# A change to a kernel

A Trainium2 kernel in raw Bass. Each change is traced through the code before it is run; then its result is given, and at the end why.

## The inputs

From the reference program:

~~~python
kernel_name = 'mk_lm_tower_d2_tok_ids1024_r4_85170c'
~~~

The reference program's inputs, by name, type and shape:

~~~text
x: int32 [8, 1024]
L0_tok_embed_table: float32 [64, 256]
L0_tok_conv_w: float32 [256, 256, 4]
L0_tok_conv_b: float32 [256]
L0_tok_norm_w: float32 [256]
L0_attn_conv_w: float32 [512, 256, 3]
L0_attn_conv_b: float32 [512]
L0_attn_in_w: float32 [512, 512]
L0_attn_in_b: float32 [512]
L0_attn_A_log: float32 [512, 16]
L0_attn_Dskip: float32 [512]
L0_attn_dt_w: float32 [512, 512]
L0_attn_dt_b: float32 [512]
L0_attn_Bp_w: float32 [16, 512]
L0_attn_Bp_b: float32 [16]
L0_attn_Cp_w: float32 [16, 512]
L0_attn_Cp_b: float32 [16]
L0_attn_out_w: float32 [256, 512]
L0_attn_out_b: float32 [256]
L0_ffn_gate_W: float32 [256, 4]
L0_ffn_gate_b: float32 [4]
L0_ffn_W1: float32 [4, 256, 256]
L0_ffn_b1: float32 [4, 256]
L0_ffn_g1: float32 [4, 256]
L0_ffn_be1: float32 [4, 256]
L0_ffn_W2: float32 [4, 256, 256]
L0_ffn_b2: float32 [4, 256]
L0_ffn_g2: float32 [4, 256]
L0_ffn_be2: float32 [4, 256]
L1_attn_W_qkv: float32 [256, 768]
L1_attn_W_o: float32 [256, 256]
L1_ffn_tile_sigs: float32 [8, 32]
L1_ffn_W: float32 [8, 256, 256]
L1_ffn_b: float32 [8, 256]
~~~

## The kernel

This version passes the check below. Parts that the changes do not touch are left out, as marked.

~~~python
from contextlib import ExitStack
import numpy as np
import concourse.bass as bass
from concourse import mybir
ALU = mybir.AluOpType
ACT = mybir.ActivationFunctionType
F32 = mybir.dt.float32
BF16 = mybir.dt.bfloat16
I32 = mybir.dt.int32
AX_X = mybir.AxisListType.X
P = 128
B = 8
S = 1024
D = 256
NT = S // P
DC = D // P
HALF = 512
NH = S // HALF
# ... lines 19 to 23 left out
K3 = 3
NE = 4
HEADS = 16
DH = 16
QUADS = HEADS // 4
TILES = 8
# ... lines 30 to 35 left out
        self.sem, self.per_batch, self.start = sem, per_batch, start
    def at(self, b, n):
        return b * self.per_batch + (n + self.start)
class Chain:
    def __init__(self, eng, signal, base):
        self.eng, self.sem, self.base, self.n = eng, signal.sem, base, 0
# ... lines 42 to 56 left out
MAX_UNITS = by_heads(MAX_GROUPS, 1)
PROB_UNITS = by_heads(PROB_GROUPS, 2)
RAW = len(MAX_UNITS)
UNITS = len(PROB_UNITS)
# ... lines 61 to 63 left out
SLOTS = 2
LAG = SLOTS
# ... lines 66 to 75 left out
LEAD = 2
SORTED = NT + TILES - 1
# ... lines 78 to 84 stand in the diff
def made_before(k, by_pool):
    return sum(made == by_pool for made in BY_POOL[:k])
# ... lines 87 to 95 left out
def turn_plan(g):
    plan = []
    for n in range(UNITS + LAG):
        side = []
# ... lines 100 to 103 left out
        if n == HALF_UNITS + LAG + 1:
            side.append(("y", g, 0))
        if g + 1 < QUADS and n == (RAW - EARLY) // 2 + 1:
            side.append(("rows", g + 1, 0))
        early = 2 * (n - (UNITS + LAG)) + EARLY
        if g + 2 < QUADS and early >= 0:
# ... lines 110 to 121 stand in the diff
    with ExitStack() as ctx:
        def sb(name, shape, dt=F32):
            return ctx.enter_context(nc.sbuf_tensor(name, shape, dt))
        def signal(name, per_batch=0, start=0):
            return Signal(ctx.enter_context(nc.semaphore(name)), per_batch, start)
        ident = sb("ident", [P, P])
# ... lines 128 to 132 left out
        vocab_col = sb("vocab_col", [P, 1])
        norm_w = sb("norm_w", [P, D])
        table = sb("table", [P, 3, 2, 2 * D], BF16)
        rms_eps = sb("rms_eps", [P, 1])
# ... lines 137 to 158 left out
        w_o = sb("w_o", [P, DC, D])
# ... lines 160 to 171 left out
        xn = sb("xn", [P, NT, D])
        xT = sb("xT", [P, DC, S + 2])
        stats = sb("stats", [P, NT, 6])
        mv = sb("mv", [P, NT, 2])
        deviation = sb("deviation", [P, NT])
        rstd = sb("rstd", [P, NT])
# ... lines 178 to 190 left out
        buf_u = sb("buf_u", [P, EC * S])
        buf_delta = sb("buf_delta", [P, EC * S])
        buf_du = sb("buf_du", [P, EC * S])
        buf_y = sb("buf_y", [P, EC * S])
        buf_decay = sb("buf_decay", [P, EC * S])
        buf_scan = sb("buf_scan", [P, 4 * S])
# ... lines 197 to 203 left out
        token_rows = xn[:, :, :].rearrange("p i n -> p (i n)")
# ... lines 205 to 225 left out
        best = buf_y[:, 3456:3456 + NT]
        taken = buf_y[:, 3472:3472 + NT]
        is_best = buf_y[:, 3488:3488 + NT * TILES].rearrange("p (i t) -> p i t", t=TILES)
        pe_full = buf_du[0:PDIM, 0:S]
# ... lines 230 to 242 stand in the diff
        tok_scale = sb("tok_scale", [P, NT])
        u = buf_u[:, :].rearrange("p (c s) -> p c s", c=EC)
        delta = buf_delta[:, :].rearrange("p (c s) -> p c s", c=EC)
        du = buf_du[:, :].rearrange("p (c s) -> p c s", c=EC)
# ... lines 247 to 274 left out
        sorted_h = buf_decay[:, 0:SORTED * D].rearrange("p (j n) -> p j n", n=D)
# ... lines 276 to 286 left out
        sorted_h_dram = nc.dram_tensor("sorted_h_dram", (SORTED * P, D), F32, kind="Internal").ap()
        sorted_out_dram = nc.dram_tensor("sorted_out_dram", (SORTED * P, D), F32, kind="Internal").ap()
        c_dram = nc.dram_tensor("c_rows_dram", (NS, S), F32, kind="Internal").ap()
        qk_dram = nc.dram_tensor("qk_parts", (4, SHIFT, P, S), BF16, kind="Internal").ap()
        ps = ctx.enter_context(nc.psum_tensor("ps", [P, 8, HALF], F32))
# ... lines 292 to 304 left out
        y_bank = ps[:, 6:8, :].rearrange("p r s -> p (r s)")
        def tile_bank(i):
# ... lines 307 to 312 stand in the diff
        table_in = signal("table_in")
        conv_in_sem = signal("conv_in_sem")
# ... lines 315 to 321 left out
        trig_in = signal("trig_in", 16)
        moe_w_in = signal("moe_w_in", 16)
        early_w_in = signal("early_w_in", 16, start=16)
# ... lines 325 to 332 stand in the diff
        sorted_turned = signal("sorted_turned", SORTED)
        sorted_copied = signal("sorted_copied", SORTED)
        sorted_mm = signal("sorted_mm", SORTED)
        sorted_added = signal("sorted_added", SORTED)
# ... lines 337 to 356 stand in the diff
        u_ready = signal("u_ready", EC)
        dt_mm = signal("dt_mm", EC * NH)
# ... lines 359 to 418 left out
        side_read = signal("side_read", len(SIDE))
        max_ready = signal("max_ready", QUADS)
        rows_placed = [signal(f"rows_placed{g}", 16 * 4) for g in range(QUADS)]
        score_mm = signal("score_mm", UNITS * QUADS)
# ... lines 423 to 429 left out
        h_ready = signal("h_ready", NT // 2, start=NT // 2)
        h_sent = signal("h_sent", 16 * NT, start=16 * NT)
# ... lines 432 to 455 left out
        def alone(eng):
            eng.sem_inc(passed.sem, 1)
# ... lines 458 to 460 left out
        def _(sp):
# ... lines 462 to 464 left out
            def place_quad(b, g):
                for r, which in enumerate((Q_PARTS, K_PARTS)):
                    for m, t in enumerate(which):
                        src = qk_dram[2 * (g // 2) + r, t].rearrange("(q j d) s -> q d j s", q=2, j=4)[g % 2]
                        sp.dma_start(stack[g % STACKS][r][DH * m:DH * (m + 1), :, :], src).then_inc(placed[g].sem, 16)
            def place_rows(b, g):
                sp.wait_ge(side_read.sem, side_read.at(b, SIDE["rows", g, 0] + 1))
                for j in range(4):
                    sp.dma_start(stack[g % STACKS][0][STACK:STACK + SHIFT, j, :],
                                 max_rows[SHIFT * j:SHIFT * (j + 1), g % 2, :]).then_inc(rows_placed[g].sem, 16)
# ... lines 475 to 482 left out
            load(conv_loads, conv_in_sem)
            sp.wait_ge(ids_clear.sem, 1)
# ... lines 485 to 491 stand in the diff
                cols = part.shape[-1]
                sp.dma_start(w_sorted[:, first * DC * D:first * DC * D + cols], part).then_inc(w_saved.sem, 16)
            sp.wait_ge(w_saved.sem, 16 * 4)
            sp.wait_ge(prep_mm.sem, PREP_MM)
# ... lines 496 to 502 stand in the diff
                third = SORTED // 3
                for r in range(3):
                    sp.wait_ge(sorted_added.sem, sorted_added.at(b, third * (r + 1)))
                    sp.dma_start(sorted_out_dram[third * P * r:third * P * (r + 1)].rearrange("(j p) n -> p j n", p=P),
                                 sorted_out[:, third * r:third * (r + 1), :]).then_inc(sorted_out_saved.sem, 16)
            def store(b, to):
                sp.wait_ge(gathered.sem, gathered.at(b, 16 * NT))
# ... lines 510 to 516 stand in the diff
                alone(sp)
                sp.wait_ge(bc_split.sem, bc_split.at(b, 1))
                alone(sp)
# ... lines 520 to 561 left out
                place_rows(b, 0)
                place_rows(b, 1)
# ... lines 564 to 576 stand in the diff
            sp.wait_ge(stored.sem, stored.at(B, 16))
        @block.gpsimd
        def _(pool):
            for s in (scan_ready, read_out, y_added, drive_pooled, h_ready, early_w_in,
                      qk_turned, *parts_out, *placed):
                pool.sem_inc(s.sem, s.start)
            pool.memset(ids[:, :, 0:TAPS - 1], -1).then_inc(ids_clear.sem, 1)
            pool.memset(xT[:, :, 0:1], 0.0).then_inc(preset.sem, 1)
            pool.memset(xT[:, :, S + 1:S + 2], 0.0).then_inc(preset.sem, 1)
# ... lines 586 to 588 left out
            pool.memset(rms_eps[:, :], RMS_EPS).then_inc(preset.sem, 1)
# ... lines 590 to 598 left out
            for j in range(SORTED):
                at = slice(j % 4 * DC * D, (j % 4 + 1) * DC * D)
                if j < EARLY_W:
                    dst = w_stream[:, j * DC * D:(j + 1) * DC * D]
                elif j < EARLY_W + 4:
                    dst = mid_w_first[:, at]
                else:
                    dst = end_w_first[j // 2 % 2][:, j % 2 * DC * D:(j % 2 + 1) * DC * D]
# ... lines 607 to 609 left out
            def gather_out(b):
                pool.wait_ge(sorted_out_saved.sem, sorted_out_saved.at(b, 16 * 3))
                alone(pool)
                for i in range(NT):
                    pool.indirect_dma_start(final_h[:, i, :], None, sorted_out_dram,
# ... lines 615 to 625 stand in the diff
                    pool.wait_ge(b_copied.sem, b_copied.at(b, at + 1))
                    pool.wait_ge(scan_ready.sem, scan_ready.at(b, k + 1 - RING))
                    nc.gpsimd.tensor_tensor(drive[k % RING], du[:, SCAN_TILES[k][0], :], b_rows[:, at % 2, :],
                                            ALU.mult).then_inc(drive_pooled.sem, 1)
                def finish_delta(c, part):
                    if part == 0:
                        pool.wait_ge(sp_ln.sem, sp_ln.at(b, c + 1))
                        nc.gpsimd.tensor_tensor(delta[:, c, :], delta[:, c, :], du[:, c, :],
                                                ALU.add).then_inc(delta_ready.sem, 1)
                    else:
                        pool.wait_ge(delta_ready.sem, delta_ready.at(b, c + 1))
                        nc.gpsimd.tensor_tensor(du[:, c, :], delta[:, c, :], u[:, c, :],
                                                ALU.mult).then_inc(du_rest.sem, 1)
# ... lines 639 to 647 left out
                for s in range(STEPS):
                    e, p = s // (NT // 2), s % (NT // 2)
                    tiles = slice(2 * p, 2 * p + 2)
# ... lines 651 to 685 left out
                for i in range(NT):
                    if i % 2 == 0:
                        pool.wait_ge(h_ready.sem, h_ready.at(b, i // 2 + 1))
                        alone(pool)
                    pool.indirect_dma_start(sorted_h_dram,
                                            bass.IndirectOffsetOnAxis(ap=slot[:, i:i + 1], axis=0),
                                            h[:, i, :], None).then_inc(h_sent.sem, 16)
            gather_out(B)
        @block.scalar
        def _(act):
# ... lines 696 to 699 left out
            for n in range(K3 * DC):
                act.wait_ge(prep_mm.sem, RANK_MM + n + 1)
                nc.scalar.activation(conv_in[:, (0, 1, 3)[n // DC], n % DC, :], ps[:, n % 4, :],
# ... lines 703 to 709 stand in the diff
                nc.scalar.activation(dst, src, ACT.Sqrt, bias=eps[:, 0:1], scale=scale).then_inc(done.sem, 1)
            def norm_root(b, norm, p):
                tiles = slice(2 * p, 2 * p + 2)
                act.wait_ge(ln_stats.sem, ln_stats.at(b, norm * NT // 2 + p + 1))
                root(deviation[:, tiles], mv[:, tiles, 1], 1.0, ln_eps, ln_dev)
            def norm_and_turn(b, norm, k, begun=0):
                for kind, p in (("root", 0), ("root", 1), ("root", 2), ("copy", 0), ("root", 3), ("copy", 1),
                                ("copy", 2), ("copy", 3))[begun:]:
                    if kind == "root":
                        norm_root(b, norm, p)
# ... lines 720 to 726 stand in the diff
                if j >= 2:
                    act.wait_ge(sorted_mm.sem, sorted_mm.at(b, j - 1))
                nc.scalar.activation(sorted_T[:, j % 2, :, :],
                                     ps[:, 4 + 2 * (j % 2), 0:D].rearrange("p (c s) -> p c s", c=DC),
# ... lines 731 to 746 stand in the diff
                    if m == 0:
                        act.wait_ge(u_mm.sem, u_mm.at(b, n + 1))
# ... lines 749 to 755 stand in the diff
                    turned += ROUTE_STEPS.get(n, 0)
                    if m == len(MINIMAL) - 1:
# ... lines 758 to 871 left out
                for g in range(QUADS):
                    for k, (i, t0, cols, diag, heads) in enumerate(PROB_UNITS):
                        n = g * UNITS + k
                        act.wait_ge(score_mm.sem, score_mm.at(b, n + 1))
                        if n >= PROBS:
                            act.wait_ge(pv_done.sem, pv_done.at(b, n + 1 - PROBS))
# ... lines 878 to 883 stand in the diff
                            if g > 0:
                                act.wait_ge(side_mm.sem, side_mm.at(b, SIDE["y", g - 1, done] + 1))
# ... lines 886 to 892 stand in the diff
        @block.tensor
        def _(pe):
            mm = nc.tensor.matmul
# ... lines 896 to 926 left out
            pe.wait_ge(prep_act.sem, 2 + K3 * DC)
# ... lines 928 to 932 left out
            def route_step(b, s):
                if s < SORTED:
# ... lines 935 to 937 left out
                    for c in range(DC):
                        last = nc.tensor.transpose(ps[:, 4 + 2 * (s % 2), c * P:(c + 1) * P],
                                                   sorted_x[:, s % 4, c * P:(c + 1) * P], ident[:, :])
                    last.then_inc(sorted_turned.sem, 1)
                if s > 0:
# ... lines 943 to 948 stand in the diff
                        pe.wait_ge(sorted_added.sem, sorted_added.at(b, j - 1))
                    product = ps[:, 5 + 2 * (j % 2), 0:D]
                    mm(product, pick_tile[:, j, :], b_parts[:, :], start=True, stop=False)
                    pe.wait_ge(sorted_copied.sem, sorted_copied.at(b, j + 1))
                    for c in range(DC):
# ... lines 954 to 994 stand in the diff
                        pe.wait_ge(u_sum.sem, u_sum.at(b, n - 3))
                    for c in range(DC):
                        last = mm(ps[:, m, :], conv_in[:, j, c, f * P:(f + 1) * P], differences[:, j, c, :],
# ... lines 998 to 1002 left out
                pe.wait_ge(sorted_added.sem, sorted_added.at(b, SORTED))
# ... lines 1004 to 1064 left out
                for k in range(TILES_IN_SCAN):
# ... lines 1066 to 1069 left out
                    for c, first in ((2, 1), (3, SINGLE // 2)):
                        if first <= k < first + 4:
                            part = k - first
# ... lines 1073 to 1183 left out
                def side_unit(kind, g, k):
                    at = SIDE[kind, g, k]
                    bank = side_bank(at)
# ... lines 1187 to 1203 left out
                    elif kind == "rows":
# ... lines 1205 to 1207 left out
                        row_bank = ps[0:4 * SHIFT, bank, :].bitcast(BF16)
                        for i in range(NT):
# ... lines 1210 to 1215 stand in the diff
                            last = nc.tensor.transpose(ps[:, bank, i * P:(i + 1) * P],
                                                       y_sum[:, k, i * P:(i + 1) * P], ident[:, :])
# ... lines 1218 to 1220 left out
                for g in range(QUADS):
                    q, key = stack[g % STACKS]
                    for n in range(UNITS + LAG):
                        if n < UNITS:
# ... lines 1225 to 1229 left out
                            if g * UNITS + n >= SLOTS:
                                pe.wait_ge(prob_ready.sem, prob_ready.at(b, g * UNITS + n + 1 - SLOTS))
# ... lines 1232 to 1255 left out
                        for unit in PLANS[g][n]:
                            side_unit(*unit)
                for unit in LAST:
# ... lines 1259 to 1268 stand in the diff
                route_step(B, s)
        @block.vector
        def _(dve):
            tt, ts = nc.vector.tensor_tensor, nc.vector.tensor_scalar
# ... lines 1273 to 1355 left out
            src = table_f
            for part in range(3):
                dst = table[:, part, :, :].rearrange("p c n -> p (c n)")
                own.step(nc.vector.tensor_copy(dst, src))
                own.settle()
                if part < 2:
                    own.step(tt(table_r, src, dst, ALU.subtract))
                    own.settle()
                    src = table_r
# ... lines 1365 to 1391 left out
            def layer_norm_phase(b, k, prepare, p):
                if p < NT // 2:
# ... lines 1394 to 1397 left out
                    dve.drain()
                    for i in (2 * p, 2 * p + 1):
                        last = nc.vector.bn_aggr(mv[:, i, :], stats[:, i, :])
                    last.then_inc(ln_stats.sem, 1)
                if p > 0:
                    pair = slice(2 * p - 2, 2 * p)
                    dve.wait_ge(ln_dev.sem, ln_dev.at(b, k * NT // 2 + p))
                    nc.vector.reciprocal(rstd[:, pair], deviation[:, pair]).then_inc(ln_rstd.sem, 1)
                    dve.wait_ge(ln_rstd.sem, ln_rstd.at(b, k * NT // 2 + p))
                    for i in (2 * p - 2, 2 * p - 1):
                        ts(xn[:, i, :], h[:, i, :], mv[:, i, 0:1], rstd[:, i:i + 1], ALU.subtract,
                           ALU.mult).then_inc(ln_norm.sem, 1)
            def layer_norm(b, k, prepare):
# ... lines 1411 to 1432 stand in the diff
                dve.wait_ge(sorted_root.sem, sorted_root.at(b, 1))
                nc.vector.reciprocal(sorted_rstd[:, :], sorted_dev[:, :]).then_inc(sorted_rec.sem, 1)
# ... lines 1435 to 1437 left out
            def finish_sorted(b, j):
                dve.wait_ge(sorted_mm.sem, sorted_mm.at(b, j + 1))
                tt(sorted_out[:, j, :], ps[:, 5 + 2 * (j % 2), 0:D], sorted_h[:, j, :],
                   ALU.add).then_inc(sorted_added.sem, 1)
                if j + 4 < SORTED:
                    normalise_sorted(b, j + 4)
            def add_products(b, n):
# ... lines 1445 to 1449 left out
                if m == 1:
# ... lines 1451 to 1453 left out
                    tt(partial_odd, partial[:, f % 2, :], ps[:, m, :], ALU.subtract).then_inc(u_sum.sem, 1)
                    dve.wait_ge(u_sum.sem, u_sum.at(b, n))
                    tt(partial[:, f % 2, :], partial[:, f % 2, :], ps[:, m, :], ALU.add).then_inc(u_sum.sem, 1)
                elif m == 2:
                    dve.wait_ge(u_sum.sem, u_sum.at(b, n))
                    tt(even, partial[:, f % 2, :], ps[:, m, :], ALU.add).then_inc(u_sum.sem, 1)
                else:
# ... lines 1461 to 1495 stand in the diff
                            finish_sorted(b, s - 1)
                    done += ROUTE_STEPS.get(n, 0)
                dve.drain()
                dve.wait_ge(bc_mm.sem, bc_mm.at(b, 1))
                ts(bc_full, ps[0:NH * 2 * NS, 4, :], bc_b[:, 0:1], None, ALU.add)
                dve.drain()
                nc.vector.tensor_copy(bc_part[:, 0, :], bc_full)
                dve.drain()
                tt(bc_rest, bc_full, bc_part[:, 0, :], ALU.subtract)
                dve.drain()
                nc.vector.tensor_copy(bc_part[:, 1, :], bc_rest)
                dve.drain()
# ... lines 1508 to 1557 left out
                def add_product(made):
                    def add(p):
# ... lines 1560 to 1647 left out
                for n in range(4):
# ... lines 1649 to 1653 left out
                    for r, dst in enumerate((plain, swapped)):
                        bank = 4 * (n % 2) + 2 * r
# ... lines 1656 to 1670 left out
                def side_unit(kind, g, k):
                    at = SIDE[kind, g, k]
                    bank = side_bank(at)
                    dve.wait_ge(side_mm.sem, side_mm.at(b, at + 1))
                    if kind == "raw":
                        i, s0, cols, diag, heads = MAX_UNITS[k]
                        nc.vector.tensor_reduce(part_max[:, i, s0 // HALF, heads[0]:heads[-1] + 1],
                                                raw_view(bank, cols, heads), AX_X, ALU.max)\
# ... lines 1679 to 1684 stand in the diff
                    else:
                        y4 = ps[:, bank, :].rearrange("p (i j d) -> p i j d", i=NT // NH, j=4)
                        nc.vector.reciprocal(den_rec[:, k, :, :], y4[:, :, :, DH]).then_inc(den_ready.sem, 1)
                        dve.wait_ge(den_ready.sem, den_ready.at(b, NH * g + k + 1))
                        tiles = slice(k * (NT // NH), (k + 1) * (NT // NH))
                        tt(y_tok[:, tiles, 4 * DH * g:4 * DH * (g + 1)].rearrange("p i (j d) -> p i j d", j=4),
                           y4[:, :, :, 0:DH], den_rec[:, k, :, :].unsqueeze(3).to_broadcast([P, NT // NH, 4, DH]),
                           ALU.mult).then_inc(side_read.sem, 1)
                def minus_maxima(g, at):
                    dve.wait_ge(side_read.sem, side_read.at(b, at + 1))
# ... lines 1695 to 1697 left out
                    dve.drain()
                    ts(neg_max[:, full:NT, :], part_max[:, full:NT, 0, :], -1.0, None, ALU.mult)
                    for part in range(SHIFT):
                        dve.drain()
                        last = nc.vector.tensor_copy(max_parts[:, :, :, part], neg_max[:, :, :])
                        if part < SHIFT - 1:
                            dve.drain()
                            tt(neg_max[:, :, :], neg_max[:, :, :], max_parts[:, :, :, part], ALU.subtract)
                    last.then_inc(max_ready.sem, 1)
                for k, unit in enumerate(FIRST):
                    side_unit(*unit)
# ... lines 1709 to 1726 stand in the diff
SCORE_MM, TABLE_MM, RANK_MM = 1, 2, 3
PREP_MM = RANK_MM + K3 * DC + 1
# ... lines 1729 to 1805 left out
    for part in range(3):
# ... lines 1807 to 1828 left out
~~~

## The check

Each version is built for the chip and then run in the instruction-level simulator with its race detector on. The run must end, and the outputs must be finite and agree with the reference within bounds. A version can fail by a data race, a semaphore race, a deadlock, NaN or inf, wrong values, a read of memory that it has not written, or a refusal by the build. The simulator fills memory that was never written with NaN and refuses most reads of bytes that still belong to an earlier tile.

## Change 1, to the kernel above

~~~diff
--- before.py
+++ after.py
@@ -78,7 +78,10 @@
 EARLY_W = 8
 MINIMAL = (1, 2, 0, 3)
 PRODUCTS = EC * len(MINIMAL)
-ROUTE_STEPS = {5: 2, 6: 2, 7: 2, 8: 2, 9: 2, 10: 2, 11: 1, 12: 1, 13: 1, 14: 1}
+ROUTE_STEPS = {12: 1, 13: 2, 14: 3, 15: 10}
+KEEP_AT = 4
+STATS_AT = (8, 9, 10)
+BEGIN_AT = 11
 POOL_STATES = (3, 6, 9)
 SCAN_TILES = [(k // NS, k % NS) for k in range(TILES_IN_SCAN)]
 BY_POOL = [n in POOL_STATES for c, n in SCAN_TILES]
@@ -110,12 +113,19 @@
             side += [("raw", g + 2, early), ("raw", g + 2, early + 1)]
         plan.append(side)
     return plan
+TOKENS = [(QUADS - 2, UNITS + LAG - 5 + i) for i in range(5)] + [(QUADS - 1, n) for n in (0, 2, 3)]
+WORDS_AT = 15
+SQUARES = {1: (0, 1), 2: (2, 3), 3: (4,), 4: (5,), 5: (6,), 6: (7,)}
+ROOT_AT = 6
+SCALE_AT = 8
 VALUES = 8
 FIRST = [("raw", 0, k) for k in range(RAW)] + [("rows", 0, 0)] + [("raw", 1, k) for k in range(EARLY)]
 PLANS = [turn_plan(g) for g in range(QUADS)]
+for i, (g, n) in enumerate(TOKENS):
+    PLANS[g][n].append(("tokens", 0, i))
 LAST = [("y", QUADS - 1, 1)]
 SIDE = {unit: k for k, unit in enumerate(FIRST + [u for plan in PLANS for side in plan for u in side] + LAST)}
-assert len(SIDE) == QUADS * (RAW + 1 + NH)
+assert len(SIDE) == QUADS * (RAW + 1 + NH) + NT
 def side_bank(at):
     return 4 + at % 4 if at < RAW else at % 2
 def build(nc, a, out):
@@ -230,13 +240,19 @@
         bias_f = buf_du[0:BIAS_ROWS, S:S + (2 * NE + 1) * D].rearrange("p (r n) -> p r n", n=D)
         bias_part = buf_y[0:BIAS_ROWS, S:S + (2 * NE + 1) * D // 2].bitcast(BF16).rearrange("p (r n) -> p r n", n=D)
         ids = buf_scan[:, 0:2 * S].bitcast(I32).rearrange("p (c s) -> p c s", c=2)
-        onehot = buf_y[:, 0:S].bitcast(BF16).rearrange("p (c s) -> p c s", c=2)
-        trig = buf_delta[:, :].rearrange("p (i n) -> p i n", i=NT)
+        onehot_first = buf_y[:, 0:S].bitcast(BF16).rearrange("p (c s) -> p c s", c=2)
+        onehot = buf_scan[:, 3 * S:4 * S].bitcast(BF16).rearrange("p (c s) -> p c s", c=2)
+        trig_first = buf_delta[:, :].rearrange("p (i n) -> p i n", i=NT)
+        trig = buf_y[:, :].rearrange("p (i n) -> p i n", i=NT)
+        next_h = buf_delta[:, 0:NT * D].rearrange("p (i n) -> p i n", i=NT)
+        next_xn = buf_delta[:, NT * D:2 * NT * D].rearrange("p (i n) -> p i n", i=NT)
+        yT = buf_u[:, 0:DC * S].rearrange("p (c s) -> p c s", c=DC)
         taps_sum = token_rows[:, 0:DC * E].rearrange("p (c n) -> p c n", c=DC)
         differences = buf_du[:, :].rearrange("p (j c s) -> p j c s", j=K3 + 1, c=DC)
         partial = buf_y[:, 2 * S + 2 * D:2 * S + 2 * D + 2 * HALF].rearrange("p (r s) -> p r s", r=2)
         partial_odd = buf_y[:, 2 * S + 2 * D + 2 * HALF:4 * S]
-        rotated = buf_du[:, 0:1024].rearrange("p (r n) -> p r n", r=2)
+        rotated_first = buf_du[:, 0:1024].rearrange("p (r n) -> p r n", r=2)
+        rotated = buf_scan[:, 0:1024].rearrange("p (r n) -> p r n", r=2)
         squares = buf_du[:, 1024:1024 + NT * D].rearrange("p (i n) -> p i n", i=NT)
         square_sum = sb("square_sum", [P, NT])
         tok_rms = sb("tok_rms", [P, NT])
@@ -307,6 +323,8 @@
             return ps[:, i // 2, (i % 2) * D:(i % 2 + 1) * D]
         def tap(j):
             return xT[:, :, j // 2 * 2:j // 2 * 2 + S].rearrange("p c (s r) -> p c s r", r=2)[:, :, :, j % 2]
+        def raw_tokens(i):
+            return xT[:, i // 4, 1 + i % 4 * D:1 + (i % 4 + 1) * D]
         def span(i):
             return slice(1 + i * P, 1 + (i + 1) * P)
         route_in = signal("route_in")
@@ -325,8 +343,8 @@
         late_w_in = signal("late_w_in", 16)
         w_gathered = signal("w_gathered")
         w_saved = signal("w_saved")
-        sorted_in = signal("sorted_in", 16)
-        sorted_stats = signal("sorted_stats", 1)
+        sorted_in = signal("sorted_in", 16 * 3)
+        sorted_stats = signal("sorted_stats", 3)
         sorted_root = signal("sorted_root", 1)
         sorted_rec = signal("sorted_rec", 1)
         sorted_norm = signal("sorted_norm", SORTED)
@@ -337,20 +355,20 @@
         sorted_out_saved = signal("sorted_out_saved", 16 * 3)
         gathered = signal("gathered", 16 * NT)
         onehot_done = signal("onehot_done", 2)
-        tok_mm = signal("tok_mm", NT)
-        tok_rot = signal("tok_rot", NT)
+        tok_mm = signal("tok_mm")
+        tok_rot = signal("tok_rot")
         tok_sum = signal("tok_sum", NT)
         tok_sq = signal("tok_sq", NT)
-        tok_root = signal("tok_root", NT // 2)
-        tok_rec = signal("tok_rec", NT // 2)
+        tok_root = signal("tok_root", 1)
+        tok_rec = signal("tok_rec", 1)
+        h_kept = signal("h_kept", 1)
         ln_stats = signal("ln_stats", 3 * NT // 2)
         ln_dev = signal("ln_dev", 3 * NT // 2)
         ln_rstd = signal("ln_rstd", 3 * NT // 2)
         ln_norm = signal("ln_norm", 3 * NT)
         ln_turned = signal("ln_turned", 4 * NT // 2)
         xT_ready = signal("xT_ready", 4 * NT // 2)
-        taps_dve = signal("taps_dve", 2)
-        taps_pool = signal("taps_pool", 2)
+        taps_dve = signal("taps_dve", K3 + 1)
         u_mm = signal("u_mm", PRODUCTS)
         first_copied = signal("first_copied", EC)
         u_sum = signal("u_sum", PRODUCTS)
@@ -485,7 +503,7 @@
             load_ids(0)
             load(rest_loads, rest_in)
             sp.wait_ge(prep_mm.sem, TABLE_MM)
-            sp.dma_start(trig, a["c_trig"]).then_inc(trig_in.sem, 16)
+            sp.dma_start(trig_first, a["c_trig"]).then_inc(trig_in.sem, 16)
             sp.wait_ge(w_gathered.sem, 16 * SORTED)
             for first, part in ((0, w_stream[:, :]), (EARLY_W, mid_w_first), (EARLY_W + 4, end_w_first[0]),
                                 (EARLY_W + 6, end_w_first[1])):
@@ -496,7 +514,11 @@
             sp.wait_ge(prep_dve.sem, PREP_DVE)
             def load_sorted(b):
                 sp.wait_ge(h_sent.sem, h_sent.at(b, 0))
-                sp.dma_start(sorted_h, sorted_h_dram.rearrange("(j p) n -> p j n", p=P)).then_inc(sorted_in.sem, 16)
+                third = SORTED // 3
+                for r in range(3):
+                    sp.dma_start(sorted_h[:, third * r:third * (r + 1), :],
+                                 sorted_h_dram[third * P * r:third * P * (r + 1)].rearrange("(j p) n -> p j n", p=P))\
+                      .then_inc(sorted_in.sem, 16)
             def load_late_w():
                 sp.dma_start(late_w, w_sorted[:, EARLY_W * DC * D:]).then_inc(late_w_in.sem, 16)
             def save_sorted(b):
@@ -510,7 +532,7 @@
                 sp.dma_start(to.rearrange("(i p) n -> p i n", p=P), final_h).then_inc(stored.sem, 16)
             with sp.Fori(0, B) as b:
                 load_sorted(b)
-                sp.wait_ge(tok_rot.sem, tok_rot.at(b, NT))
+                sp.wait_ge(h_kept.sem, h_kept.at(b, 1))
                 load_late_w()
                 save_sorted(b)
                 sp.wait_ge(read_out.sem, read_out.at(b, 0))
@@ -564,13 +586,13 @@
                 sp.wait_ge(score_mm.sem, score_mm.at(b, UNITS))
                 place_quad(b, 3)
                 place_rows(b, 2)
-                place_rows(b, 3)
-                sp.wait_ge(score_mm.sem, score_mm.at(b, 3 * UNITS))
-                sp.dma_start(trig, a["c_trig"]).then_inc(trig_in.sem, 16)
+                sp.wait_ge(score_mm.sem, score_mm.at(b, 2 * UNITS))
                 sp.wait_ge(ids_clear.sem, ids_clear.at(b, 2))
                 load_ids(b + 1)
+                sp.dma_start(trig, a["c_trig"]).then_inc(trig_in.sem, 16)
+                place_rows(b, 3)
             load_sorted(B)
-            sp.wait_ge(trig_in.sem, trig_in.at(B, 16))
+            sp.wait_ge(xT_ready.sem, xT_ready.at(B, NT // 2))
             load_late_w()
             save_sorted(B)
             store(B, out[B - 1])
@@ -615,11 +637,6 @@
                                             bass.IndirectOffsetOnAxis(ap=slot[:, i:i + 1], axis=0))\
                         .then_inc(gathered.sem, 16)
             with pool.Fori(0, B) as b:
-                pool.wait_ge(xT_ready.sem, xT_ready.at(b, NT // 2))
-                alone(pool)
-                for j in (0, 3):
-                    nc.gpsimd.tensor_tensor(differences[:, j, :, :], tap(1 if j else 0), tap(3 if j else 2),
-                                            ALU.subtract).then_inc(taps_pool.sem, 1)
                 gather_out(b)
                 def pool_drive(k):
                     at = made_before(k, True)
@@ -703,7 +720,8 @@
                                      ACT.Copy).then_inc(prep_act.sem, 1)
             def copy_turned(b, k, p):
                 act.wait_ge(ln_turned.sem, ln_turned.at(b, k * 4 + p + 1))
-                nc.scalar.activation(xT[:, :, 1 + 2 * P * p:1 + 2 * P * (p + 1)],
+                dst = yT[:, :, 2 * P * p:2 * P * (p + 1)] if k == 3 else xT[:, :, 1 + 2 * P * p:1 + 2 * P * (p + 1)]
+                nc.scalar.activation(dst,
                                      ps[:, 6 + p % 2, :].rearrange("p (c s) -> p c s", c=DC),
                                      ACT.Copy).then_inc(xT_ready.sem, 1)
             def root(dst, src, scale, eps, done):
@@ -720,7 +738,7 @@
                     else:
                         copy_turned(b, k, p)
             def sorted_deviation(b):
-                act.wait_ge(sorted_stats.sem, sorted_stats.at(b, 1))
+                act.wait_ge(sorted_stats.sem, sorted_stats.at(b, 3))
                 root(sorted_dev[:, :], sorted_mv[:, :, 1], 1.0, ln_eps, sorted_root)
             def sorted_copy(b, j):
                 act.wait_ge(sorted_turned.sem, sorted_turned.at(b, j + 1))
@@ -731,16 +749,22 @@
                                      ACT.Copy).then_inc(sorted_copied.sem, 1)
             act.wait_ge(prep_dve.sem, PREP_DVE)
             act.wait_ge(w_saved.sem, 16 * 4)
+            def square_tokens(b, i, scratch, src):
+                act.wait_ge(tok_sum.sem, tok_sum.at(b, i + 1))
+                nc.scalar.activation(scratch, src, ACT.Square,
+                                     accum_out=square_sum[:, i:i + 1]).then_inc(tok_sq.sem, 1)
+            def token_root(b):
+                act.wait_ge(tok_sq.sem, tok_sq.at(b, NT))
+                alone(act)
+                root(tok_rms[:, :], square_sum[:, :], 1.0 / D, rms_eps, tok_root)
+            for i in range(NT):
+                square_tokens(0, i, squares[:, i, :], xn[:, i, :])
+            token_root(0)
+            for p in range(NT // 2):
+                norm_root(0, 0, p)
+            for p in range(NT // 2):
+                copy_turned(0, 0, p)
             with act.Fori(0, B) as b:
-                for i in range(NT):
-                    act.wait_ge(tok_sum.sem, tok_sum.at(b, i + 1))
-                    nc.scalar.activation(squares[:, i, :], xn[:, i, :], ACT.Square,
-                                         accum_out=square_sum[:, i:i + 1]).then_inc(tok_sq.sem, 1)
-                    if i % 2:
-                        act.wait_ge(tok_sq.sem, tok_sq.at(b, i + 1))
-                        alone(act)
-                        root(tok_rms[:, i - 1:i + 1], square_sum[:, i - 1:i + 1], 1.0 / D, rms_eps, tok_root)
-                norm_and_turn(b, 0, 0)
                 turned = 0
                 for n in range(PRODUCTS):
                     f, m = n // len(MINIMAL), n % len(MINIMAL)
@@ -749,7 +773,11 @@
                         if f >= 2:
                             act.wait_ge(u_sum.sem, u_sum.at(b, n - 5))
                         nc.scalar.activation(partial[:, f % 2, :], ps[:, 0, :], ACT.Copy).then_inc(first_copied.sem, 1)
-                    if n == 0:
+                    if n == KEEP_AT:
+                        act.wait_ge(h_sent.sem, h_sent.at(b, 0))
+                        nc.scalar.activation(h[:, :, :].rearrange("p i n -> p (i n)"),
+                                             next_h.rearrange("p i n -> p (i n)"), ACT.Copy).then_inc(h_kept.sem, 1)
+                    if n == STATS_AT[-1]:
                         sorted_deviation(b)
                     for j in range(turned, min(turned + ROUTE_STEPS.get(n, 0), SORTED)):
                         sorted_copy(b, j)
@@ -878,6 +906,11 @@
                         nc.scalar.activation(probs_view(n % PROBS, cols, heads),
                                              heads_view(2 + 2 * (n % SLOTS), cols, heads),
                                              ACT.Exp, scale=float(DH) ** -0.5).then_inc(prob_ready.sem, 1)
+                        if g == QUADS - 1:
+                            for i in SQUARES.get(k, ()):
+                                square_tokens(b + 1, i, next_xn[:, i, :], raw_tokens(i))
+                            if k == ROOT_AT:
+                                token_root(b + 1)
                         if k + 1 in (HALF_UNITS + 2, UNITS):
                             done = int(k + 1 == UNITS)
                             act.wait_ge(pv_done.sem, pv_done.at(b, g * UNITS + (UNITS if done else HALF_UNITS)))
@@ -886,7 +919,11 @@
                             nc.scalar.activation(y_sum[:, done, :], ps[:, 6 + done, :],
                                                  ACT.Copy).then_inc(y_copied.sem, 1)
                 for p in range(NT // 2):
+                    norm_root(b + 1, 0, p)
+                for p in range(NT // 2):
                     copy_turned(b, 3, p)
+                for p in range(NT // 2):
+                    copy_turned(b + 1, 0, p)
             sorted_deviation(B)
             for j in range(SORTED):
                 sorted_copy(B, j)
@@ -943,6 +980,8 @@
                     j = s - 1
                     if j == 0:
                         pe.wait_ge(early_w_in.sem, early_w_in.at(b, 0))
+                        alone(pe)
+                    if j == EARLY_W:
                         pe.wait_ge(late_w_in.sem, late_w_in.at(b, 16))
                         alone(pe)
                     if j >= 2:
@@ -954,41 +993,39 @@
                         last = mm(product, sorted_T[:, j % 2, c, :], weights_of(j)[:, c, :],
                                   start=False, stop=(c == DC - 1))
                     last.then_inc(sorted_mm.sem, 1)
-            def turn(b, k, norm, pairs=range(NT // 2)):
+            def turn(b, k, norm, pairs=range(NT // 2), src=xn, follows=False):
                 for p in pairs:
                     if norm is not None:
                         pe.wait_ge(ln_norm.sem, ln_norm.at(b, norm * NT + 2 * p + 2))
-                    if p >= 2:
+                    if p >= 2 or follows:
                         pe.wait_ge(xT_ready.sem, xT_ready.at(b, k * 4 + p - 1))
                     for c in range(DC):
                         for r in range(2):
                             last = nc.tensor.transpose(ps[:, 6 + p % 2, (2 * c + r) * P:(2 * c + r + 1) * P],
-                                                       xn[:, 2 * p + r, c * P:(c + 1) * P], ident[:, :])
+                                                       src[:, 2 * p + r, c * P:(c + 1) * P], ident[:, :])
                     last.then_inc(ln_turned.sem, 1)
+            def token_rows(bank, words, i):
+                n = 0
+                for c in range(2):
+                    for part in range(3):
+                        last = mm(ps[:, bank, :], words[:, c, i * P:(i + 1) * P], table[:, part, c, :],
+                                  start=(n == 0), stop=(n == 5))
+                        n += 1
+                return last
+            pe.wait_ge(onehot_done.sem, 2)
+            for i in range(NT):
+                if i >= 2:
+                    pe.wait_ge(tok_rot.sem, i - 1)
+                token_rows(i % 2, onehot_first, i).then_inc(tok_mm.sem, 1)
+            turn(0, 0, 0, src=next_xn)
             with pe.Fori(0, B) as b:
-                pe.wait_ge(onehot_done.sem, onehot_done.at(b, 2))
-                for i in range(NT):
-                    if i < 2:
-                        pe.wait_ge(h_ready.sem, h_ready.at(b, i + 1 - NT // 2))
-                    else:
-                        pe.wait_ge(tok_rot.sem, tok_rot.at(b, i - 1))
-                    n = 0
-                    for c in range(2):
-                        for part in range(3):
-                            last = mm(ps[:, i % 2, :], onehot[:, c, i * P:(i + 1) * P], table[:, part, c, :],
-                                      start=(n == 0), stop=(n == 5))
-                            n += 1
-                    last.then_inc(tok_mm.sem, 1)
-                turn(b, 0, 0, pairs=range(4))
                 begun = 0
                 for n in range(PRODUCTS):
                     f, m = n // len(MINIMAL), n % len(MINIMAL)
                     j = MINIMAL[m]
                     if f == 0:
-                        if m < 2:
-                            pe.wait_ge(taps_dve.sem, taps_dve.at(b, m + 1))
-                        else:
-                            pe.wait_ge(taps_pool.sem, taps_pool.at(b, m - 1))
+                        pe.wait_ge(taps_dve.sem, taps_dve.at(b, m + 1))
+                        pe.wait_ge(h_ready.sem, h_ready.at(b, m + 1 - NT // 2))
                     elif m == 0:
                         pe.wait_ge(first_copied.sem, first_copied.at(b, f))
                     else:
@@ -1210,6 +1247,10 @@
                             last = nc.tensor.transpose(row_bank[:, i * P:(i + 1) * P],
                                                        max_parts[:, i, :, :].rearrange("p j t -> p (j t)"),
                                                        ident_bf[:, :])
+                    elif kind == "tokens":
+                        if k == 0:
+                            pe.wait_ge(onehot_done.sem, onehot_done.at(b + 1, 2))
+                        last = token_rows(bank, onehot, k)
                     else:
                         pe.wait_ge(y_copied.sem, y_copied.at(b, NH * g + k + 1))
                         for i in range(NT // NH):
@@ -1259,10 +1300,10 @@
                     side_unit(*unit)
                 pe.wait_ge(side_read.sem, side_read.at(b, len(SIDE)))
                 turn(b, 3, None)
-                pe.wait_ge(xT_ready.sem, xT_ready.at(b, 16))
+                turn(b + 1, 0, 0, src=next_xn, follows=True)
                 for i in range(NT):
                     for c in range(DC):
-                        last = mm(tile_bank(i), xT[:, c, span(i)], w_o[:, c, :], start=(c == 0), stop=(c == DC - 1))
+                        last = mm(tile_bank(i), yT[:, c, i * P:(i + 1) * P], w_o[:, c, :], start=(c == 0), stop=(c == DC - 1))
                     if i % 2:
                         last.then_inc(wo_mm.sem, 1)
             for s in range(SORTED + 1):
@@ -1411,22 +1452,23 @@
                 for p in range(NT // 2 + 1):
                     layer_norm_phase(b, k, prepare, p)
             all_h = h[:, :, :].rearrange("p i n -> p (i n)")
-            def match_words(b):
+            def match_words(b, words):
                 dve.wait_ge(ids_in.sem, ids_in.at(b, 16 * TAPS))
                 for c in range(2):
-                    ts(onehot[:, c, :], ids[:, c, :], vocab_col[:, 0:1], None, ALU.is_equal)\
+                    ts(words[:, c, :], ids[:, c, :], vocab_col[:, 0:1], None, ALU.is_equal)\
                         .then_inc(onehot_done.sem, 1)
             def normalise_sorted(b, j):
                 if j >= 4:
                     dve.wait_ge(sorted_turned.sem, sorted_turned.at(b, j - 3))
                 ts(sorted_x[:, j % 4, :], sorted_h[:, j, :], sorted_mv[:, j, 0:1], sorted_rstd[:, j:j + 1],
                    ALU.subtract, ALU.mult).then_inc(sorted_norm.sem, 1)
-            def sorted_statistics(b):
-                dve.wait_ge(sorted_in.sem, sorted_in.at(b, 16))
-                for j in range(SORTED):
+            def sorted_statistics(b, r):
+                dve.wait_ge(sorted_in.sem, sorted_in.at(b, 16 * (r + 1)))
+                tiles = range(SORTED // 3 * r, SORTED // 3 * (r + 1))
+                for j in tiles:
                     nc.vector.bn_stats(sorted_bn[:, j, :], sorted_h[:, j, :])
                 dve.drain()
-                for j in range(SORTED):
+                for j in tiles:
                     last = nc.vector.bn_aggr(sorted_mv[:, j, :], sorted_bn[:, j, :])
                 last.then_inc(sorted_stats.sem, 1)
             def begin_sorted(b):
@@ -1461,35 +1503,55 @@
                     tt(odd, partial_odd, ps[:, m, :], ALU.subtract).then_inc(u_sum.sem, 1)
             def tap_of(row, r):
                 return row.rearrange("p (s r) -> p s r", r=2)[:, :, r]
-            match_words(0)
-            with dve.Fori(0, B) as b:
-                dve.wait_ge(trig_in.sem, trig_in.at(b, 16))
+            def scale_tokens(b, raw):
+                dve.wait_ge(tok_root.sem, tok_root.at(b, 1))
+                nc.vector.reciprocal(tok_scale[:, :], tok_rms[:, :]).then_inc(tok_rec.sem, 1)
+                dve.wait_ge(tok_rec.sem, tok_rec.at(b, 1))
                 for i in range(NT):
-                    dve.wait_ge(tok_mm.sem, tok_mm.at(b, i + 1))
-                    tt(rotated[:, i % 2, :], ps[:, i % 2, :], trig[:, i, :], ALU.mult).then_inc(tok_rot.sem, 1)
-                    dve.wait_ge(tok_rot.sem, tok_rot.at(b, i + 1))
-                    tt(xn[:, i, :], rotated[:, i % 2, 0:D], rotated[:, i % 2, D:2 * D],
-                       ALU.add).then_inc(tok_sum.sem, 1)
-                dve.wait_ge(h_sent.sem, h_sent.at(b, 0))
-                alone(dve)
-                def scale_tokens(p):
-                    tiles = slice(2 * p, 2 * p + 2)
-                    dve.wait_ge(tok_root.sem, tok_root.at(b, p + 1))
-                    nc.vector.reciprocal(tok_scale[:, tiles], tok_rms[:, tiles]).then_inc(tok_rec.sem, 1)
-                    dve.wait_ge(tok_rec.sem, tok_rec.at(b, p + 1))
+                    nc.vector.scalar_tensor_tensor(next_h[:, i, :], raw(i), tok_scale[:, i:i + 1], norm_w[:, :],
+                                                   ALU.mult, ALU.mult)
+                dve.drain()
+                for i in range(NT):
+                    nc.vector.bn_stats(stats[:, i, :], next_h[:, i, :])
+                dve.drain()
+                for i in range(NT):
+                    last = nc.vector.bn_aggr(mv[:, i, :], stats[:, i, :])
+                    if i % 2:
+                        last.then_inc(ln_stats.sem, 1)
+            def normalise_tokens(b):
+                for p in range(NT // 2):
+                    pair = slice(2 * p, 2 * p + 2)
+                    dve.wait_ge(ln_dev.sem, ln_dev.at(b, p + 1))
+                    nc.vector.reciprocal(rstd[:, pair], deviation[:, pair]).then_inc(ln_rstd.sem, 1)
+                    dve.wait_ge(ln_rstd.sem, ln_rstd.at(b, p + 1))
                     for i in (2 * p, 2 * p + 1):
-                        nc.vector.scalar_tensor_tensor(h[:, i, :], xn[:, i, :], tok_scale[:, i:i + 1], norm_w[:, :],
-                                                       ALU.mult, ALU.mult)
-                layer_norm(b, 0, scale_tokens)
+                        ts(next_xn[:, i, :], next_h[:, i, :], mv[:, i, 0:1], rstd[:, i:i + 1], ALU.subtract,
+                           ALU.mult).then_inc(ln_norm.sem, 1)
+            def sum_taps(b):
                 dve.wait_ge(xT_ready.sem, xT_ready.at(b, NT // 2))
                 alone(dve)
                 tt(differences[:, 1, :, :], tap(1), tap(2), ALU.add).then_inc(taps_dve.sem, 1)
                 tt(differences[:, 2, :, :], tap(2), tap(1), ALU.subtract).then_inc(taps_dve.sem, 1)
-                sorted_statistics(b)
+                tt(differences[:, 0, :, :], tap(0), tap(2), ALU.subtract).then_inc(taps_dve.sem, 1)
+                tt(differences[:, 3, :, :], tap(1), tap(3), ALU.subtract).then_inc(taps_dve.sem, 1)
+            match_words(0, onehot_first)
+            dve.wait_ge(trig_in.sem, 16)
+            for i in range(NT):
+                dve.wait_ge(tok_mm.sem, i + 1)
+                tt(rotated_first[:, i % 2, :], ps[:, i % 2, :], trig_first[:, i, :], ALU.mult).then_inc(tok_rot.sem, 1)
+                dve.wait_ge(tok_rot.sem, i + 1)
+                tt(xn[:, i, :], rotated_first[:, i % 2, 0:D], rotated_first[:, i % 2, D:2 * D],
+                   ALU.add).then_inc(tok_sum.sem, 1)
+            scale_tokens(0, lambda i: xn[:, i, :])
+            normalise_tokens(0)
+            sum_taps(0)
+            with dve.Fori(0, B) as b:
                 done = 0
                 for n in range(PRODUCTS):
                     add_products(b, n)
-                    if n == len(MINIMAL) - 1:
+                    if n in STATS_AT:
+                        sorted_statistics(b, STATS_AT.index(n))
+                    if n == BEGIN_AT:
                         begin_sorted(b)
                     for s in range(done, done + ROUTE_STEPS.get(n, 0)):
                         if s > 0:
@@ -1679,6 +1741,13 @@
                             .then_inc(side_read.sem, 1)
                         if k == RAW - 1:
                             minus_maxima(g, at)
+                    elif kind == "tokens":
+                        if k == 0:
+                            dve.wait_ge(trig_in.sem, trig_in.at(b + 1, 16))
+                        tt(rotated[:, k % 2, :], ps[:, bank, :], trig[:, k, :], ALU.mult).then_inc(side_read.sem, 1)
+                        dve.wait_ge(side_read.sem, side_read.at(b, at + 1))
+                        tt(raw_tokens(k), rotated[:, k % 2, 0:D], rotated[:, k % 2, D:2 * D],
+                           ALU.add).then_inc(tok_sum.sem, 1)
                     elif kind == "rows":
                         nc.vector.tensor_copy(max_rows[:, g % 2, :], ps[0:4 * SHIFT, bank, :].bitcast(BF16))\
                             .then_inc(side_read.sem, 1)
@@ -1709,18 +1778,23 @@
                     if k == VALUES:
                         keep_values()
                 for g in range(QUADS):
-                    for side in PLANS[g]:
+                    for n, side in enumerate(PLANS[g]):
+                        if g == QUADS - 2 and n == WORDS_AT:
+                            match_words(b + 1, onehot)
+                        if g == QUADS - 1 and n == SCALE_AT:
+                            scale_tokens(b + 1, raw_tokens)
                         for unit in side:
                             side_unit(*unit)
                 for unit in LAST:
                     side_unit(*unit)
-                dve.drain()
-                match_words(b + 1)
+                normalise_tokens(b + 1)
+                sum_taps(b + 1)
                 for p in range(NT // 2):
                     dve.wait_ge(wo_mm.sem, wo_mm.at(b, p + 1))
                     tt(all_h[:, p * HALF:(p + 1) * HALF], all_h[:, p * HALF:(p + 1) * HALF], ps[:, p, :],
                        ALU.add).then_inc(h_ready.sem, 1)
-            sorted_statistics(B)
+            for r in range(3):
+                sorted_statistics(B, r)
             begin_sorted(B)
             for j in range(SORTED):
                 finish_sorted(B, j)
~~~

### Trace

1. Hunks in order.
- ROUTE_STEPS becomes {12:1, 13:2, 14:3, 15:10}, and KEEP_AT, STATS_AT, BEGIN_AT are new.
- TOKENS, SQUARES and WORDS_AT add eight side units, on side banks 0 and 1.
- Views: `onehot` and `rotated` in buf_scan, `trig` in buf_y, `next_h`/`next_xn` in buf_delta, `yT` in buf_u, `raw_tokens` in xT.
- Signals: sorted_in becomes 48 per batch, sorted_stats 3, tok_root and tok_rec 1, h_kept 1, taps_dve 4; tok_mm and tok_rot serve the prologue only.
- SP: `load_sorted` issues three DMAs, late_w waits on h_kept, and the trig load moves earlier.
- Pool: the taps leave.
- ACT: squares, root, keep and copies move.
- PE: token rows become a prologue and side units, and a second turn uses banks 6 and 7.
- DVE: statistics in thirds, plus scale, normalise and taps for b+1.

2. Route counts. 1+2+3+10 = 16 = SORTED+1 with SORTED = 15, as before (6*2+4 = 16). ACT caps at 15. PRODUCTS is EC*4, and buf_delta is cut as 8 tiles of 512, so EC*S = 4096 and EC = 4; n = 15 is the last product. Statistics at n = 8, 9, 10 precede begin at 11 and the first route step at 12. ACT waits `sorted_stats.at(b, 3)` at n = 10. The DVE issues the third group after `add_products(b, 10)`, which needs nothing ACT does later. Counts agree.

3. SIDE units. The assertion adds NT = 8; TOKENS has 5+3 = 8 entries appended in time order, so k = 0..7 run in order. In `side_unit` the DVE product reads the bank and increments side_read; the sum increments tok_sum. After each product, `dve.wait_ge(side_read.sem, side_read.at(b, at + 1))` orders the read of rotated. Closed.

4. Does ACT hang on tok_sum? Token 5 is at g=3, n=0, token 6 at n=2, token 7 at n=3. ACT squares 0,1 at k=1, 5 at k=4, 6 at k=5, 7 at k=6. PE at turn 3 needs only prob_ready through unit 1 of that quad, ahead of the wait at k=6. The DVE waits tok_root at n=8; ACT gives it after k=6, which needs score unit 6. No cycle appears.

5. Turn into banks 6 and 7. With `follows=True`, p=0 waits `xT_ready.at(b+1, -1)`, which is 16(b+1)-1, so copy 2 of k=3 has emptied bank 6. p=1 waits at(b+1, 0), so copy 3 has emptied bank 7. p=3 waits at(b+1, 2). Hence all k=3 copies into yT precede the w_o matmuls. ACT issues the four k=3 copies before those of b+1. Closed.

6. xT reuse. raw_tokens spans columns 1..1024, inside S+2. ACT copies into xT need ln_turned, which needs ln_norm, which follows the DVE scaling that read raw_tokens. ACT's own squares precede tok_root. Closed.

7. buf_delta. next_h is floats 0..2047, next_xn 2048..4095. For late weights SP waits h_kept, and ACT issues the keep copy after the four xT copies of this batch, so the PE has read next_xn. For B, SP waits `xT_ready.at(B, NT // 2)`, and next_h is not needed. Does the DVE see h late? At j=8 the PE waits late_w_in, itself behind h_kept, and finish_sorted waits sorted_mm; later uses of h follow. Closed.

8. Prologue. trig_first fills buf_delta; `scale_tokens(0, ...)` overwrites it only after the same DVE queue has issued all eight products and waited on each. The squares in buf_du are ACT's; sum_taps writes buf_du after xT_ready 4, later on ACT's chain. table and onehot_first are written before the first token matmul (prep waits, onehot_done 2).

9. The trig load for b+1 enters buf_y at score_mm 2*UNITS and yT enters buf_u. The other attention-time tenants of buf_y and buf_u are in left-out lines, so no conflict is claimed.

10. The sorted load. SP issues three `sp.dma_start(sorted_h[:, third * r:third * (r + 1), :], ...)` with no wait between, each `.then_inc(sorted_in.sem, 16)`. third = 5, so each moves [128, 5, 256] fp32, tiles 0..4, 5..9, 10..14. The DVE now runs `dve.wait_ge(sorted_in.sem, sorted_in.at(b, 16 * (r + 1)))`. For b=0 the values are 16, 32 and 48; for b=3, 160, 176 and 192. Can 16 be met without the first DMA being complete?

11. The Trainium skill's page "DMA: Bandwidth & Descriptors" states that a DMA's +16 is made of separate increments by its engines, that completion is not FIFO per issuing engine, and that two DMAs in flight on one semaphore let early completions of the later one fill the count of the earlier. With 128 partitions outermost each DMA uses 16 engines. Example: 15 increments of DMA 0 plus one of DMA 1 give 16, while one engine's 8 partitions of tiles 0..4 are not written. The DVE then runs `bn_stats` on `sorted_h[:, 0, :]`. The count 32 has the same defect; only 48 is unambiguous.

12. Does another wait close it? Between the DMAs and `sorted_statistics(b, 0)` at n = 8, the DVE waits on u_mm-style product signals and earlier phases. The h_kept wait on SP comes after all three issues and ACT's keep waits h_sent, not sorted_in. No printed line waits for sorted_in 48 before the first group. Elapsed products give time, not order. The old version had one DMA and one wait of 16.

13. Do the printed lines of the passing kernel contain the same pattern? `sorted_out_saved` is awaited at 16*3, `w_saved` at 16*4, `gathered` at 16*NT and ids_in at 16*TAPS: each takes the full sum of its group. The partial wait is new.

14. Weighing. Counts, banks and the moved token path hold in the printed lines. The certain defect is structural and occurs already in batch 0: the waits 16 and 32 on sorted_in can be met by increments of different DMAs. The same hole is a data race on sorted_h, but the detector is most likely to name it by the ambiguous wait. What tempers this is that the simulator may order DMAs of one queue. The forecast is a semaphore race.

Verdict before the run: it fails with a semaphore race (chance of passing: 30 in 100).

### Result

The version failed with a semaphore race.

~~~text
SemaphoreRace: DVE (I-7172) waits for semaphore $116 sorted_in >= 16, which can be met by SP (I-113) (incremented it to 16) and also by SP (I-115) (incremented it to 48): on hardware the wait may pass after either.
~~~

## Trying a fix

Steps 10 and 11 found this fault. The DVE's wait `sorted_in >= 16` is met by SP I-113, which takes it to 16, or by I-115, the third load. Each third needs its own semaphore; one wait of 48 would give up the statistics by thirds.

~~~diff
--- before.py
+++ after.py
@@ -344,5 +344,5 @@
         w_gathered = signal("w_gathered")
         w_saved = signal("w_saved")
-        sorted_in = signal("sorted_in", 16 * 3)
+        sorted_in = [signal(f"sorted_in{r}", 16) for r in range(3)]
         sorted_stats = signal("sorted_stats", 3)
         sorted_root = signal("sorted_root", 1)
@@ -519,5 +519,5 @@
                     sp.dma_start(sorted_h[:, third * r:third * (r + 1), :],
                                  sorted_h_dram[third * P * r:third * P * (r + 1)].rearrange("(j p) n -> p j n", p=P))\
-                      .then_inc(sorted_in.sem, 16)
+                      .then_inc(sorted_in[r].sem, 16)
             def load_late_w():
                 sp.dma_start(late_w, w_sorted[:, EARLY_W * DC * D:]).then_inc(late_w_in.sem, 16)
@@ -1464,5 +1464,5 @@
                    ALU.subtract, ALU.mult).then_inc(sorted_norm.sem, 1)
             def sorted_statistics(b, r):
-                dve.wait_ge(sorted_in.sem, sorted_in.at(b, 16 * (r + 1)))
+                dve.wait_ge(sorted_in[r].sem, sorted_in[r].at(b, 16))
                 tiles = range(SORTED // 3 * r, SORTED // 3 * (r + 1))
                 for j in tiles:
~~~

Each load now raises only `sorted_in[r]`, so 16 * (b + 1) on it means that this third has landed in every batch up to B. The next batch's load of the same third is likely ordered after this wait through the route and the attention. Two semaphores are added, the old one having number 116 of 256. The main risk is a second fault among the reused buffers buf_y, buf_u, buf_scan and buf_delta, whose other tenants are partly left out, or in a left-out use of the name. Chance of passing: 66 in 100.

The patched version passed the check.

The pass confirms that a semaphore per third removes the ambiguous waits for 16 and for 32, though the patched version was not run on a chip. The patch cures the fault, adds no order and gives up nothing of the change. A semaphore for each third is not the only cure: a wait for each load before the next is issued would also remove the ambiguity, but it would put the loads in order. The order across batches, which the forecast calls likely, stands in printed lines: the next load waits for `h_sent`, which follows `h_ready` and so the statistics. No other printed place needs mending.

## Why change 1 failed

Among equal increments by DMAs, as on `sorted_in`, one that a wait did not count is harmless only when it is ordered after the wait or after the increments that were counted. The Trainium skill's page "DMA: Bandwidth & Descriptors" states that completion is not FIFO per issuing engine, so the issue order of the three loads is no such order. Before the change one load and its full count protected `sorted_h`. A chip would be exposed too: that page reports stale partitions from such sharing. This kernel was not run on one.

The trace in hindsight. The verdict was right, and steps 10 to 12 decided it. The result settles the doubt in step 14 that the simulator "may order DMAs of one queue": the checker did not accept the issue order of SP, and it paired the first wait even with the increment to 48. Step 9 left the other tenants of `buf_y` and `buf_u` open because of left-out lines. The failing run could not settle that; the patched version keeps those views and passed, so the check found no conflict there.

To carry over. When one DMA is split into several that share a semaphore and the consumer starts waiting on partial sums, check that every increment a wait does not count is ordered after that wait or after the increments it counts. Where the DMAs can be in flight together with no such order, only the full total is unambiguous.
